# Embedding gathers, pairwise feature dot products and a three-layer MLP

A Trainium2 kernel in raw Bass, and a series of changes to it. Each change is traced through the code, then its result is given.

The kernel scores 512 samples in four blocks of 128: it fetches embedding rows, forms each sample's field-by-field dot products and runs them through a three-layer network. The gpsimd queue gathers 115 of the 118 fetches into the ring `rows`, while the sync and scalar queues load the three `SINGLE` fetches row by row; four small tables are looked up on the tensor engine with one-hot masks. The tensor engine works in pairs of fetches: it transposes into `xt_ps`, multiplies groups into `gram_ps`, and slips in lookups and MLP stages, while the vector and scalar engines follow behind it and copy PSUM results to SBUF. The last block's MLP runs in four sets of 32 samples, the later ones after the pair loop. Explicit semaphores order the engines against one another, including in the use of each of the eight PSUM banks.

## The inputs

The reference program's inputs, by name, type and shape:

~~~text
dense_ctx: float32 [512, 16]
ids: int32 [512, 32]
tbl_0: float32 [12500, 256]
tbl_1: float32 [1000, 256]
tbl_2: float32 [1000, 256]
tbl_3: float32 [1250, 256]
tbl_4: float32 [12500, 256]
tbl_5: float32 [12500, 256]
tbl_6: float32 [12500, 256]
tbl_7: float32 [1000, 256]
tbl_8: float32 [12500, 256]
tbl_9: float32 [1000, 256]
tbl_10: float32 [1250, 256]
tbl_11: float32 [1250, 256]
tbl_12: float32 [1000, 256]
tbl_13: float32 [1250, 256]
tbl_14: float32 [1000, 256]
tbl_15: float32 [1000, 256]
tbl_16: float32 [12500, 256]
tbl_17: float32 [1250, 256]
tbl_18: float32 [12500, 256]
tbl_19: float32 [1250, 256]
tbl_20: float32 [12500, 256]
tbl_21: float32 [1250, 256]
tbl_22: float32 [1250, 256]
tbl_23: float32 [1000, 256]
tbl_24: float32 [1000, 256]
tbl_25: float32 [1250, 256]
tbl_26: float32 [1250, 256]
tbl_27: float32 [1250, 256]
tbl_28: float32 [1250, 256]
tbl_29: float32 [1250, 256]
tbl_30: float32 [1000, 256]
tbl_31: float32 [1000, 256]
W_top1: float32 [512, 512]
b_top1: float32 [512]
W_top2: float32 [512, 256]
b_top2: float32 [256]
W_top3: float32 [256, 1]
~~~

## The kernel

This version passes the check below.

~~~python
from contextlib import ExitStack
import concourse.bass as bass
from concourse import mybir
F32 = mybir.dt.float32
I32 = mybir.dt.int32
U8 = mybir.dt.uint8
ALU = mybir.AluOpType
ACT = mybir.ActivationFunctionType
P = 128
FIELDS = 32
QUADS = P // FIELDS
BATCH = 512
DIM = 256
CHUNKS = DIM // P
GROUPS = BATCH // QUADS
SLOTS = FIELDS // QUADS
H1 = 512
H2 = 256
N1 = H1 // P
N2 = H2 // P
DENSE = 16
ROW_BYTES = DIM * 4
BLOCK = 128
BLOCKS = BATCH // BLOCK
BLOCK_GROUPS = BLOCK // QUADS
HOTS = (0, 4, 4, 2)
HOT = max(HOTS)
HOT_CHUNKS = 8
HOT_BATCH = BATCH - BLOCK
UNIT = tuple((l, b) for b in range(BLOCKS - 1) for l in range(HOT - HOTS[b + 1], HOT))
UNITS = len(UNIT)
UNIT_STEPS = HOT_CHUNKS * CHUNKS
MASKS = 3
COLD = tuple(FIELDS - hot for hot in HOTS)
OWN = tuple(QUADS * cold for cold in COLD)
BLOCK_FETCHES = tuple(BLOCK_GROUPS - hot for hot in HOTS)
FIRST_FETCH = tuple(sum(BLOCK_FETCHES[:b]) for b in range(BLOCKS))
FETCHES = sum(BLOCK_FETCHES)
PAIRS = FETCHES // 2
RING = 24
PARTS = tuple((BLOCK_GROUPS * b + first, BLOCK_GROUPS * b + end) for b in range(BLOCKS)
              for first, end in (((0, 16), (16, 32)) if b < BLOCKS - 2 else
                                 ((0, 16), (16, 24), (24, 32)) if b < BLOCKS - 1 else
                                 ((0, 8), (8, 16), (16, 24), (24, 32))))
SET = 32
SETS = BLOCK // SET
FIRST_SET = len(PARTS) - SETS
HALF = FIELDS // 2
FOURS = HALF // QUADS
PACKED = FOURS + 1
ALONE = ((3, 15, 0), (2, 11, 60))
MOVED = ((1, 7, 20, 0), (0, 3, 24, 1))
DENSE_ALONE = 104
MOVES = len(ALONE) + len(MOVED)
SINGLE = (43, 83, 109)
SP_ROWS = 320
ACT_ROWS = P * len(SINGLE) - SP_ROWS
ACT_ROW_PAIRS = range(10, 42)
LOAD = 32
GATHERED = tuple(n for n in range(FETCHES) if n not in SINGLE)
FIRST_IDLE_PASSES = (26, 36)
WIDE = H2 // QUADS
TAIL = H2 + WIDE
SETS_AT = {52: ("h1", 0), 53: ("turn", 0), 54: ("h2", 0), 55: ("h1", 1), 56: ("turn", 1), 57: ("h2", 1)}
def block_of(fetch):
    return max(b for b in range(BLOCKS) if fetch >= FIRST_FETCH[b])
def group_of(fetch):
    b = block_of(fetch)
    return BLOCK_GROUPS * b + fetch - FIRST_FETCH[b]
def groups_by(pair):
    fetch = 2 * pair + 2
    return group_of(fetch) if fetch < FETCHES else GROUPS
def last_pair(b):
    return (FIRST_FETCH[b] + BLOCK_FETCHES[b]) // 2 - 1
def dots_by_pair():
    at = {}
    for part, (_, end) in enumerate(PARTS[:-1]):
        ready = next(pair for pair in range(PAIRS) if groups_by(pair) >= end)
        if part >= FIRST_SET:
            first, pieces = ready + 1, ((0, 4), (4, 8))
        elif end == BLOCK_GROUPS * (BLOCKS - 1):
            first, pieces = ready + 2, ((0, 8),)
        elif end == BLOCK_GROUPS * (BLOCKS - 1) - 8:
            first, pieces = ready + 2, ((0, 4), (4, 8))
        else:
            first, pieces = ready + 2, ((0, 2), (2, 4), (4, 6), (6, 8))
        for i, piece in enumerate(pieces):
            at.setdefault(first + i, []).append((part, piece))
    return at
DOTS_AT = dots_by_pair()
MOVE_AT = {**{20 + n: ((0, n),) for n in range(MOVES)}, **{34 + n: ((1, n),) for n in range(MOVES)},
           45: ((2, 0), (2, 1)), 46: ((2, 2), (2, 3))}
def mlp_stages():
    at = {}
    for n in range(2 * N1):
        at.setdefault(26 + n, []).append(("h1", 0, n // 2, n % 2, 2))
    for m in range(N2):
        at.setdefault(35 + m, []).append(("h2", 0, m))
    at.setdefault(38, []).append(("y", 0))
    for n in range(N1):
        at.setdefault(40 + n, []).append(("h1", 1, n // 2, n % 2, 2))
    for m in range(2, N1):
        at.setdefault(42 + m, []).append(("h1", 1, m, 0, 1))
    for m in range(N2):
        at.setdefault(47, []).append(("h2", 1, m))
    at.setdefault(48, []).append(("y", 1))
    for m in range(N1):
        at.setdefault(48 + m, []).append(("h1", 2, m, 0, 1))
    for m in range(N2):
        at.setdefault(53, []).append(("h2", 2, m))
    at.setdefault(54, []).append(("y", 2))
    return at
MLP_AT = mlp_stages()
def lookups_by_pair():
    at = {}
    pair = 1
    for unit in range(UNITS):
        first = 0
        for steps in (5, 5, 6) if unit in (0, 1, 2, 7) else (3, 3, 3, 3, 4) if unit > 7 else (4, 4, 4, 4):
            at[pair] = (unit, first, first + steps)
            first += steps
            pair += 1
    return at
LOOKUP_AT = lookups_by_pair()
UNIT_END = {unit: pair for pair, (unit, _, end) in LOOKUP_AT.items() if end == UNIT_STEPS}
FIRST_USE = {l: min(n for n, (table, _) in enumerate(UNIT) if table == l) for l, _ in UNIT}
UNIT_START = {unit: pair for pair, (unit, first, _) in LOOKUP_AT.items() if first == 0}
TAIL_AT = 17
LOAD_AT = {TAIL_AT: ("tail",), 1: ("table", 1, 0), 2: ("table", 1, 1), 4: ("table", 2, 0), 5: ("table", 2, 1), 6: ("ids", 1),
           7: ("table", 3, 0), 8: ("table", 3, 1), 9: ("ids", 2),
           **{10 + n: ("w1_packed", n) for n in range(PACKED)}, 16: ("w2",),
           **{24 + n: ("w1", n) for n in range(SLOTS)}}
def tower_kernel(nc, ids, single_ids, hot_ids, hot_tables, tables, dense, w1, w1_packed, w2, vectors, tail, y):
    with ExitStack() as ctx:
        def sb(name, shape, dt=F32):
            return ctx.enter_context(nc.sbuf_tensor(name, shape, dt))
        def psum(name, shape):
            return ctx.enter_context(nc.psum_tensor(name, shape, F32))
        def sem(name):
            return ctx.enter_context(nc.semaphore(name))
        ids_sb = sb("ids_sb", [P, 2, FETCHES], I32)
        idx = sb("idx", [P, FETCHES], I32)
        ident = sb("ident", [P, P])
        rows = sb("rows", [P, RING, DIM])
        single_sb = sb("single_sb", [1, 2, SP_ROWS + ACT_ROWS], I32)
        row_at = sb("row_at", [1, SP_ROWS + ACT_ROWS], I32)
        single_rows = sb("single_rows", [P, len(SINGLE), DIM])
        hot_ids_sb = sb("hot_ids_sb", [P, BLOCKS - 1, HOT, BLOCK], I32)
        hot_number_i = sb("hot_number_i", [P, HOT_CHUNKS], I32)
        hot_number = sb("hot_number", [P, HOT_CHUNKS])
        hot_sb = sb("hot_sb", [P, HOT, HOT_CHUNKS, DIM])
        mask = sb("mask", [P, MASKS, HOT_CHUNKS, BLOCK])
        hot_xt = sb("hot_xt", [P, CHUNKS, HOT_BATCH, HOT])
        xt = sb("xt", [P, 2, CHUNKS, 2, QUADS, FIELDS])
        last_xt = sb("last_xt", [P, BLOCKS - 1, CHUNKS, HOT, QUADS, FIELDS])
        z = sb("z", [P, SLOTS, BATCH])
        z_alone = sb("z_alone", [P, BATCH - BLOCK])
        w1_sb = sb("w1_sb", [P, SLOTS, H1])
        w1_packed_sb = sb("w1_packed_sb", [P, PACKED, H1])
        w2_sb = sb("w2_sb", [P, N1, H2])
        vec_sb = sb("vec_sb", [P, N1 + 2 * N2])
        h1 = sb("h1", [P, N1, BLOCK])
        tail_sb = sb("tail_sb", [P, TAIL])
        set_sums = sb("set_sums", [P, SETS, P])
        set_h1 = sb("set_h1", [P, SETS, QUADS, SET])
        set_terms = sb("set_terms", [P, SETS, WIDE])
        set_parts = sb("set_parts", [P, SETS])
        first_row = sb("first_row", [P, SET])
        adder = sb("adder", [P, SET])
        h2 = sb("h2", [P, N2, BLOCK])
        y_row = sb("y_row", [1, BATCH])
        single_u8 = single_rows[:].bitcast(U8)
        tables_u8 = tables.rearrange("r d -> (r d)").bitcast(U8)
        b1 = vec_sb[:, 0:N1]
        b2 = vec_sb[:, N1:N1 + N2]
        w3 = vec_sb[:, N1 + N2:N1 + 2 * N2]
        b2_row = tail_sb[:, 0:H2]
        w3_wide = tail_sb[:, H2:TAIL]
        xt_ps = psum("xt_ps", [P, 2, CHUNKS, 2, P])
        gram_ps = psum("gram_ps", [P, 3, 16, FIELDS])
        hot_ps = psum("hot_ps", [P, 4, BLOCK])
        act_ps = psum("act_ps", [P, 4, BLOCK])
        dve_ps = psum("dve_ps", [P, 4, BLOCK])
        h1_ps = [act_ps[:, 0, :], dve_ps[:, 0, :], act_ps[:, 1, :], dve_ps[:, 1, :]]
        h2_ps = [act_ps[:, 2, :], dve_ps[:, 2, :]]
        y_ps = dve_ps[0:1, 3, :]
        last_ps = [xt_ps[:, PAIRS % 2, 0, 0, :], hot_ps[:, 0, :]]
        last_shared_ps = [xt_ps[:, PAIRS % 2, 0:1, 0:1, OWN[-1]:P], hot_ps[:, 0:1, OWN[-1]:P].unsqueeze(1)]
        last_banks = [gram_ps[:, n].rearrange("p a b -> p (a b)")[:, 0:P]
                      for n in ((len(PARTS) - 2) % 3, (len(PARTS) - 3) % 3)]
        set_sum_ps = [hot_ps[:, 2, :]] * (SETS - 1) + [last_banks[0]]
        set_turned_ps = [hot_ps[:, 3, :]] * (SETS - 1) + [last_banks[1]]
        set_h2_ps = [act_ps[:, 3, 0:WIDE]] * (SETS - 1) + [dve_ps[:, 0, 0:WIDE]]
        set_y_ps = [xt_ps[0:1, n // (SETS - 1), 0, 0, SET * n:SET * (n + 1)] for n in range(SETS)]
        ids_loaded = sem("ids_loaded")
        single_loaded = sem("single_loaded")
        hot_ids_loaded = [sem(f"hot_ids_loaded_{n}") for n in range(BLOCKS - 1)]
        hot_loaded = [[sem(f"hot_loaded_{l}_{n}") for n in range(2)] for l in range(HOT)]
        dense_loaded = sem("dense_loaded")
        w1_loaded = sem("w1_loaded")
        w1_packed_loaded = sem("w1_packed_loaded")
        z_zeroed = sem("z_zeroed")
        dense_alone_loaded = sem("dense_alone_loaded")
        moved = [sem(f"moved_{b}") for b in range(BLOCKS - 1)]
        w2_loaded = sem("w2_loaded")
        vec_loaded = sem("vec_loaded")
        idx_ready = sem("idx_ready")
        row_summed = sem("row_summed")
        row_at_ready = sem("row_at_ready")
        ident_zeroed = sem("ident_zeroed")
        ident_ready = sem("ident_ready")
        numbered = sem("numbered")
        number_ready = sem("number_ready")
        mask_ready = sem("mask_ready")
        looked_up = sem("looked_up")
        hot_copied = sem("hot_copied")
        rows_landed = [sem(f"rows_landed_{n}") for n in range(RING)]
        single_landed = [sem(f"single_landed_{n}") for n in range(len(SINGLE))]
        transposed = sem("transposed")
        xt_ready = sem("xt_ready")
        xt_last_dve = sem("xt_last_dve")
        xt_last_act = sem("xt_last_act")
        hot_placed = sem("hot_placed")
        hot_placed_last = sem("hot_placed_last")
        gram_done = sem("gram_done")
        adder_ready = sem("adder_ready")
        tail_loaded = sem("tail_loaded")
        set_summed = sem("set_summed")
        set_copied = sem("set_copied")
        last_copied_dve = sem("last_copied_dve")
        set_turned = sem("set_turned")
        set_h1_act = sem("set_h1_act")
        last_h1_dve = sem("last_h1_dve")
        set_h2_done = sem("set_h2_done")
        set_parts_dve = sem("set_parts_dve")
        set_y_done = sem("set_y_done")
        z_dve = sem("z_dve")
        z_act = sem("z_act")
        h1_done = sem("h1_done")
        h1_act = sem("h1_act")
        h1_dve = sem("h1_dve")
        h2_done = sem("h2_done")
        h2_act = sem("h2_act")
        h2_dve = sem("h2_dve")
        y_done = sem("y_done")
        y_copied = sem("y_copied")
        y_stored = sem("y_stored")
        z_by_quad = z[:].rearrange("p s (g q) -> p q g s", q=QUADS)
        def copy_dots(copy, quads, part, piece):
            first, end = PARTS[part]
            for q, jq in [(q, jq) for q in quads for jq in range(QUADS)][piece[0]:piece[1]]:
                if first < BLOCK_GROUPS * (BLOCKS - 1):
                    last = copy(
                        z_by_quad[FIELDS * jq:FIELDS * (jq + 1), q, first:end, :].rearrange(
                            "p g (h s) -> p g h s", s=FOURS),
                        gram_ps[FIELDS * q:FIELDS * (q + 1), part % 3, 0:end - first, :].rearrange(
                            "p g (h j s) -> p j g h s", j=QUADS, s=FOURS)[:, jq])
                    continue
                lo = 1 if jq == 0 else 0
                last = copy(
                    z_by_quad[FIELDS * jq:FIELDS * (jq + 1), q, first:end, lo:SLOTS],
                    gram_ps[FIELDS * q:FIELDS * (q + 1), part % 3, 0:end - first, SLOTS * jq + lo:SLOTS * (jq + 1)])
            return last
        def copy_own(copy, pair, places):
            bank = pair % 2
            if block_of(2 * pair) == 0:
                return copy(xt[:, bank, :, places].rearrange("p k l q f -> p (k l q f)"),
                            xt_ps[:, bank, :, places].rearrange("p k l r -> p (k l r)"))
            b = block_of(2 * pair)
            return copy(xt[:, bank, :, places].rearrange("p k l q f -> p (k l) q f")[:, :, :, 0:COLD[b]],
                        xt_ps[:, bank, :, places, 0:OWN[b]].rearrange("p k l (q f) -> p (k l) q f", q=QUADS))
        def copy_shared(copy, fetch, ps, chunks, count):
            b = block_of(fetch)
            field = fetch - FIRST_FETCH[b]
            to = last_xt[:, b - 1, chunks, 0:HOTS[b]].rearrange("p k g q f -> p k (g q) f")
            return copy(to[:, :, :, field:field + count].rearrange("p k s f -> p k f s"), ps)
        def place_hot(copy, pair):
            s = QUADS * group_of(2 * pair) - BLOCK
            b = block_of(2 * pair)
            return copy(xt[:, pair % 2].rearrange("p k l q f -> p k (l q) f")[:, :, :, COLD[b]:FIELDS],
                        hot_xt[:, :, s:s + 2 * QUADS, HOT - HOTS[b]:HOT])
        def place_hot_last(copy, b):
            s = BLOCK * b - QUADS * HOTS[b]
            return copy(last_xt[:, b - 1, :, 0:HOTS[b]].rearrange("p k g q f -> p k (g q) f")[:, :, :, COLD[b]:FIELDS],
                        hot_xt[:, :, s:s + QUADS * HOTS[b], HOT - HOTS[b]:HOT])
        def fetch_rows(engine, kind, lo, hi):
            _, starts = nc.values_load_multi_w_load_instructions(
                row_at[:, lo:hi], engines=[kind], min_val=0, max_val=(tables.shape[0] - 1) * ROW_BYTES,
                skip_runtime_bounds_check_because="each DMA checks its own address against the table's end")
            for n, start in enumerate(starts):
                at, p = divmod(lo + n, P)
                yield engine.dma_start(single_u8[p:p + 1, at, :], tables_u8[bass.ds(start, ROW_BYTES)]
                                       ).then_inc(single_landed[at], 16)
        block = ctx.enter_context(nc.Block())
        @block.sync
        def _(sp):
            sp.dma_start(ids_sb[:], ids).then_inc(ids_loaded, 16)
            sp.dma_start(single_sb[:], single_ids).then_inc(single_loaded, 16)
            sp.wait_ge(row_at_ready, 1)
            for lo in range(0, SP_ROWS, LOAD):
                for _ in fetch_rows(sp, mybir.EngineType.SP, lo, min(lo + LOAD, SP_ROWS)):
                    pass
            sp.wait_ge(y_copied, BLOCKS + 1)
            sp.dma_start(y.rearrange("b o -> o b"), y_row[:]).then_inc(y_stored, 16)
            sp.wait_ge(y_stored, 16)
        @block.gpsimd
        def _(pool):
            nc.gpsimd.iota(hot_number_i[:], pattern=[[1, HOT_CHUNKS]], base=0,
                           channel_multiplier=HOT_CHUNKS).then_inc(numbered, 1)
            nc.gpsimd.memset(ident[:], 0.0).then_inc(ident_zeroed, 1)
            pool.wait_ge(ident_zeroed, 1)
            nc.gpsimd.affine_select(out=ident[:], in_=ident[:], compare_op=ALU.not_equal, fill=1.0,
                                    base=0, pattern=[[-1, P]], channel_multiplier=1).then_inc(ident_ready, 1)
            pool.wait_ge(idx_ready, 1)
            for n, fetch in enumerate(GATHERED):
                if n == RING:
                    pool.wait_ge(idx_ready, 2)
                if n >= RING:
                    pool.wait_ge(transposed, GATHERED[n - RING] + 1)
                pool.indirect_dma_start(rows[:, n % RING, :], None, tables,
                                        bass.IndirectOffsetOnAxis(idx[:, fetch:fetch + 1], 0)
                                        ).then_inc(rows_landed[n % RING], 16)
        @block.tensor
        def _(pe):
            def fetched(fetch):
                if fetch in SINGLE:
                    n = SINGLE.index(fetch)
                    pe.wait_ge(single_landed[n], 16 * P)
                    return single_rows[:, n, :]
                n = GATHERED.index(fetch)
                pe.wait_ge(rows_landed[n % RING], 16 * (n // RING + 1))
                return rows[:, n % RING, :]
            def transpose_fetch(fetch):
                x = fetched(fetch)
                for k in range(CHUNKS):
                    last = nc.tensor.transpose(xt_ps[:, fetch // 2 % 2, k, fetch % 2, :], x[:, P * k:P * (k + 1)],
                                               ident[:])
                last.then_inc(transposed, 1)
            def gram_group(g, group_xt):
                part = max(n for n in range(len(PARTS)) if g >= PARTS[n][0])
                at = g - PARTS[part][0]
                if at == 0 and part >= 3:
                    pe.wait_ge(z_dve, part - 2)
                    pe.wait_ge(z_act, part - 2)
                for k in range(CHUNKS):
                    for q in range(QUADS):
                        x = group_xt[:, k, q, :]
                        last = nc.tensor.matmul(gram_ps[FIELDS * q:FIELDS * (q + 1), part % 3, at, :],
                                                x, x, start=(k == 0), stop=(k == CHUNKS - 1))
                last.then_inc(gram_done, 1)
            def gram_fetch(fetch):
                gram_group(group_of(fetch), xt[:, fetch // 2 % 2, :, fetch % 2])
            def gram_last(b):
                pe.wait_ge(hot_placed_last, b)
                for n in range(HOTS[b]):
                    gram_group(BLOCK_GROUPS * (b + 1) - HOTS[b] + n, last_xt[:, b - 1, :, n])
            def wait_placed(pair):
                if block_of(2 * pair) > 0:
                    pe.wait_ge(hot_placed, pair - last_pair(0))
            def gram_pair(pair):
                pe.wait_ge(xt_ready, pair + 1)
                wait_placed(pair)
                for place in range(2):
                    gram_fetch(2 * pair + place)
                b = block_of(2 * pair)
                if b and pair == last_pair(b):
                    gram_last(b)
            def look_up(unit, first, end):
                l, b = UNIT[unit]
                for step in range(first, end):
                    k, c = divmod(step, HOT_CHUNKS)
                    if step == 0:
                        pe.wait_ge(mask_ready, unit + 1)
                        if unit:
                            pe.wait_ge(hot_copied, unit)
                    if unit == FIRST_USE[l] and k == 0 and c % (HOT_CHUNKS // 2) == 0:
                        pe.wait_ge(hot_loaded[l][2 * c // HOT_CHUNKS], 16)
                    last = nc.tensor.matmul(hot_ps[:, k, :], hot_sb[:, l, c, P * k:P * (k + 1)],
                                            mask[:, unit % MASKS, c, :],
                                            start=(c == 0), stop=(c == HOT_CHUNKS - 1))
                if end == UNIT_STEPS:
                    last.then_inc(looked_up, 1)
            def idle(passes):
                for _ in range(passes):
                    nc.tensor.transpose(hot_ps[:, 0, :], ident[:], ident[:])
            def h1_part(b, m, n, count):
                if n == 0:
                    if m == 0 and b:
                        pe.wait_ge(h2_act, b)
                    elif m == 1 and b:
                        pe.wait_ge(y_copied, b)
                    elif m >= 2:
                        pe.wait_ge(h1_dve if m % 2 else h1_act, 2 * b + 1)
                if n == 0 and m == 0:
                    parts = sum(end <= BLOCK_GROUPS * (b + 1) for _, end in PARTS)
                    pe.wait_ge(z_dve, parts)
                    pe.wait_ge(z_act, parts)
                    if b == 0:
                        pe.wait_ge(dense_alone_loaded, 16)
                        pe.wait_ge(w1_packed_loaded, 16 * PACKED)
                    pe.wait_ge(moved[b], 16 * MOVES)
                middle = PACKED - PACKED // count
                for s in range(middle * n, PACKED if n == count - 1 else middle):
                    samples = slice(BLOCK * b, BLOCK * (b + 1))
                    last = nc.tensor.matmul(h1_ps[m], w1_packed_sb[:, s, P * m:P * (m + 1)],
                                            z[:, FOURS + s, samples] if s < FOURS else z_alone[:, samples],
                                            start=(s == 0), stop=(s == PACKED - 1))
                if n == count - 1:
                    last.then_inc(h1_done, 1)
            def set_h1_sums(n):
                if n == 0:
                    pe.wait_ge(dense_loaded, 16)
                    pe.wait_ge(w1_loaded, 16 * SLOTS)
                    pe.wait_ge(hot_copied, UNITS)
                elif n < SETS - 1:
                    pe.wait_ge(set_h1_act, n)
                pe.wait_ge(z_dve, FIRST_SET + n + 1)
                pe.wait_ge(z_act, FIRST_SET + n + 1)
                first = BLOCK * (BLOCKS - 1) + SET * n
                for s in range(SLOTS):
                    for m in range(N1):
                        last = nc.tensor.matmul(set_sum_ps[n][SET * m:SET * (m + 1), :], z[:, s, first:first + SET],
                                                w1_sb[:, s, P * m:P * (m + 1)],
                                                start=(s == 0), stop=(s == SLOTS - 1))
                last.then_inc(set_summed, 1)
            def set_turn(n):
                if n == SETS - 1:
                    pe.wait_ge(last_copied_dve, 1)
                else:
                    pe.wait_ge(set_copied, n + 1)
                nc.tensor.transpose(set_turned_ps[n], set_sums[:, n, :], ident[:]).then_inc(set_turned, 1)
            def set_h2(n):
                if n == 0:
                    pe.wait_ge(tail_loaded, 16)
                    pe.wait_ge(adder_ready, 1)
                    pe.wait_ge(h2_act, BLOCKS - 1)
                elif n == SETS - 1:
                    pe.wait_ge(y_copied, BLOCKS - 1)
                else:
                    pe.wait_ge(set_parts_dve, n)
                for t in range(QUADS):
                    nc.tensor.matmul(set_h2_ps[n][SET * t:SET * (t + 1), :], first_row[:],
                                     b2_row[:, WIDE * t:WIDE * (t + 1)], start=True, stop=False)
                if n == SETS - 1:
                    pe.wait_ge(last_h1_dve, 1)
                else:
                    pe.wait_ge(set_h1_act, n + 1)
                for k in range(N1):
                    for t in range(QUADS):
                        last = nc.tensor.matmul(set_h2_ps[n][SET * t:SET * (t + 1), :], set_h1[:, n, k, :],
                                                w2_sb[:, k, WIDE * t:WIDE * (t + 1)],
                                                start=False, stop=(k == N1 - 1))
                last.then_inc(set_h2_done, 1)
            def set_y(n):
                pe.wait_ge(set_parts_dve, n + 1)
                nc.tensor.matmul(set_y_ps[n], set_parts[:, n:n + 1], adder[:]).then_inc(set_y_done, 1)
            def set_at(pair):
                if pair in SETS_AT:
                    kind, n = SETS_AT[pair]
                    if kind == "h1":
                        set_h1_sums(n)
                    elif kind == "turn":
                        set_turn(n)
                    else:
                        set_h2(n)
            def h2_part(b, m):
                if b == 0:
                    pe.wait_ge(w2_loaded, 16)
                pe.wait_ge(h1_act, 2 * b + 2)
                for k in (0, 2, 1, 3):
                    if m == 0 and k % 2:
                        pe.wait_ge(h1_dve, 2 * b + k // 2 + 1)
                    last = nc.tensor.matmul(h2_ps[m], w2_sb[:, k, P * m:P * (m + 1)],
                                            h1[:, k, :], start=(k == 0), stop=(k == N1 - 1))
                last.then_inc(h2_done, 1)
            def y_all(b):
                if b == 0:
                    pe.wait_ge(vec_loaded, 16)
                pe.wait_ge(h2_dve, b + 1)
                for m in reversed(range(N2)):
                    if m == 0:
                        pe.wait_ge(h2_act, b + 1)
                    last = nc.tensor.matmul(y_ps, w3[:, m:m + 1], h2[:, m, :],
                                            start=(m == N2 - 1), stop=(m == 0))
                last.then_inc(y_done, 1)
            def mlp_at(pair):
                for kind, *what in MLP_AT.get(pair, ()):
                    if kind == "h1":
                        h1_part(*what)
                    elif kind == "h2":
                        h2_part(*what)
                    else:
                        y_all(*what)
            pe.wait_ge(ident_ready, 1)
            idle(FIRST_IDLE_PASSES[0])
            for place in range(2):
                transpose_fetch(place)
            idle(FIRST_IDLE_PASSES[1])
            for pair in range(1, PAIRS - 1):
                for place in range(2):
                    transpose_fetch(2 * pair + place)
                gram_pair(pair - 1)
                if pair in LOOKUP_AT:
                    look_up(*LOOKUP_AT[pair])
                mlp_at(pair)
                set_at(pair)
            gram_pair(PAIRS - 2)
            transpose_fetch(FETCHES - 2)
            x = fetched(FETCHES - 1)
            pe.wait_ge(set_h1_act, 2)
            for k in range(CHUNKS):
                last = nc.tensor.transpose(last_ps[k], x[:, P * k:P * (k + 1)], ident[:])
            last.then_inc(transposed, 1)
            pe.wait_ge(xt_ready, PAIRS)
            wait_placed(PAIRS - 1)
            gram_fetch(FETCHES - 2)
            pe.wait_ge(xt_last_dve, 1)
            pe.wait_ge(xt_last_act, 1)
            gram_fetch(FETCHES - 1)
            gram_last(BLOCKS - 1)
            set_h1_sums(SETS - 2)
            set_h1_sums(SETS - 1)
            set_turn(SETS - 2)
            set_turn(SETS - 1)
            set_y(0)
            set_y(1)
            set_h2(SETS - 2)
            set_h2(SETS - 1)
            set_y(SETS - 2)
            set_y(SETS - 1)
        def last_own(copy, k):
            return copy(xt[:, (PAIRS - 1) % 2, k, 1, :, 0:COLD[-1]],
                        last_ps[k][:, 0:OWN[-1]].rearrange("p (q f) -> p q f", q=QUADS))
        def last_shared(copy, k):
            return copy_shared(copy, FETCHES - 1, last_shared_ps[k], slice(k, k + 1), 1)
        @block.vector
        def _(dve):
            dve.wait_ge(ids_loaded, 16)
            for lo, hi in ((0, RING + 1), (RING + 1, FETCHES)):
                nc.vector.tensor_tensor(idx[:, lo:hi], ids_sb[:, 0, lo:hi], ids_sb[:, 1, lo:hi],
                                        ALU.add).then_inc(idx_ready, 1)
            dve.wait_ge(single_loaded, 16)
            nc.vector.tensor_tensor(row_at[:], single_sb[:, 0, :], single_sb[:, 1, :],
                                    ALU.add).then_inc(row_summed, 1)
            dve.wait_ge(row_summed, 1)
            nc.vector.tensor_scalar(row_at[:], row_at[:], ROW_BYTES, None, ALU.mult).then_inc(row_at_ready, 1)
            nc.vector.memset(z_alone[:], 0.0).then_inc(z_zeroed, 1)
            nc.vector.memset(z[0:FIELDS, 0, BATCH - BLOCK:BATCH], 1.0).then_inc(z_zeroed, 1)
            dve.wait_ge(numbered, 1)
            nc.vector.tensor_copy(hot_number[:], hot_number_i[:]).then_inc(number_ready, 1)
            def make_mask(unit):
                l, b = UNIT[unit]
                if unit == 0:
                    dve.wait_ge(number_ready, 1)
                if unit == 0 or b != UNIT[unit - 1][1]:
                    dve.wait_ge(hot_ids_loaded[b], 16)
                if unit >= MASKS:
                    dve.wait_ge(looked_up, unit - MASKS + 1)
                for c in range(HOT_CHUNKS):
                    last = nc.vector.tensor_scalar(mask[:, unit % MASKS, c, :],
                                                   hot_ids_sb[:, b, l, :],
                                                   hot_number[:, c:c + 1], None, ALU.is_equal)
                last.then_inc(mask_ready, 1)
            def copy_pair(pair):
                dve.wait_ge(transposed, 2 * pair + 2)
                if block_of(2 * pair):
                    copy_shared(nc.vector.tensor_copy, 2 * pair, xt_ps[:, pair % 2, :, :, OWN[block_of(2 * pair)]:P],
                                slice(0, CHUNKS), 2)
                copy_own(nc.vector.tensor_copy, pair, slice(0, 2)).then_inc(xt_ready, 1)
            def dots(part, piece):
                dve.wait_ge(gram_done, PARTS[part][1])
                last = copy_dots(nc.vector.tensor_copy, (0, 1), part, piece)
                if piece[1] == 8:
                    last.then_inc(z_dve, 1)
            def h1_relu(b, m):
                dve.wait_ge(h1_done, N1 * b + m + 1)
                nc.vector.tensor_scalar(h1[:, m, :], h1_ps[m], b1[:, m:m + 1], 0.0,
                                        ALU.add, ALU.max).then_inc(h1_dve, 1)
            def h2_relu(b):
                dve.wait_ge(h2_done, N2 * b + 2)
                nc.vector.tensor_scalar(h2[:, 1, :], h2_ps[1], b2[:, 1:2], 0.0,
                                        ALU.add, ALU.max).then_inc(h2_dve, 1)
            def y_copy(b):
                dve.wait_ge(y_done, b + 1)
                nc.vector.tensor_copy(y_row[:, BLOCK * b:BLOCK * (b + 1)], y_ps).then_inc(y_copied, 1)
            def set_sum_terms(n):
                if n == 0:
                    dve.wait_ge(tail_loaded, 16)
                dve.wait_ge(set_h2_done, n + 1)
                nc.vector.scalar_tensor_tensor(set_terms[:, n, :], set_h2_ps[n], 0.0, w3_wide, ALU.max, ALU.mult,
                                               accum_out=set_parts[:, n:n + 1]).then_inc(set_parts_dve, 1)
            def mlp_behind(pair):
                if SETS_AT.get(pair - 1, ("", 0))[0] == "h2":
                    set_sum_terms(SETS_AT[pair - 1][1])
                for kind, b, *what in MLP_AT.get(pair - 1, ()):
                    if kind == "h1" and what[0] % 2 and what[1] == what[2] - 1:
                        h1_relu(b, what[0])
                    elif kind == "h2" and what[0] == 1:
                        h2_relu(b)
                    elif kind == "y":
                        y_copy(b)
            for pair in range(PAIRS - 1):
                if pair == 2:
                    dve.wait_ge(vec_loaded, 16)
                mlp_behind(pair)
                copy_pair(pair)
                if pair == 0:
                    make_mask(0)
                    make_mask(1)
                for unit in range(2, UNITS):
                    if pair == UNIT_START[unit] - 2:
                        make_mask(unit)
                for part, piece in DOTS_AT.get(pair, ()):
                    dots(part, piece)
                if pair == UNIT_END[UNITS - 1]:
                    dve.wait_ge(ident_ready, 1)
                    for q in range(QUADS):
                        here = slice(SET * q, SET * (q + 1))
                        nc.vector.tensor_copy(adder[here, :], ident[here, here])
                    nc.vector.tensor_copy(first_row[:], ident[:, 0:1].to_broadcast([P, SET])
                                          ).then_inc(adder_ready, 1)
            part = len(PARTS) - 1
            dve.wait_ge(transposed, FETCHES - 1)
            copy_shared(nc.vector.tensor_copy, FETCHES - 2, xt_ps[:, (PAIRS - 1) % 2, :, 0:1, OWN[-1]:P],
                        slice(0, CHUNKS), 1)
            copy_own(nc.vector.tensor_copy, PAIRS - 1, slice(0, 1)).then_inc(xt_ready, 1)
            dve.wait_ge(transposed, FETCHES)
            last_own(nc.vector.tensor_copy, 0)
            last_shared(nc.vector.tensor_copy, 0).then_inc(xt_last_dve, 1)
            dots(part, (0, 8))
            set_sum_terms(1)
            n = SETS - 1
            dve.wait_ge(set_summed, SETS)
            nc.vector.tensor_copy(set_sums[:, n, :], set_sum_ps[n]).then_inc(last_copied_dve, 1)
            dve.wait_ge(set_turned, SETS)
            nc.vector.tensor_scalar(set_h1[:, n].rearrange("p m s -> p (m s)"), set_turned_ps[n], 0.0, None,
                                    ALU.max).then_inc(last_h1_dve, 1)
            set_sum_terms(SETS - 2)
            set_sum_terms(SETS - 1)
            first = BLOCK * (BLOCKS - 1)
            for half, (lo, hi) in enumerate(((0, SETS - 1), (SETS - 1, SETS))):
                dve.wait_ge(set_y_done, hi)
                nc.vector.tensor_copy(y_row[:, first + SET * lo:first + SET * hi],
                                      xt_ps[0:1, half, 0, 0, SET * lo:SET * hi]).then_inc(y_copied, 1)
        @block.scalar
        def _(act):
            hot_by_row = hot_tables.rearrange("l (p c) d -> l p c d", c=HOT_CHUNKS)
            def load_table(l, n):
                half = slice(n * HOT_CHUNKS // 2, (n + 1) * HOT_CHUNKS // 2)
                act.dma_start(hot_sb[:, l, half, :], hot_by_row[l, :, half, :]).then_inc(hot_loaded[l][n], 16)
            def load_ids(b):
                act.dma_start(hot_ids_sb[:, b].rearrange("p l n -> p (l n)"),
                              hot_ids[b:b + 1, :].to_broadcast([P, HOT * BLOCK])
                              ).then_inc(hot_ids_loaded[b], 16)
            act.wait_ge(ids_loaded, 16)
            load_ids(0)
            act.wait_ge(rows_landed[0], 16)
            load_table(UNIT[0][0], 0)
            load_table(UNIT[0][0], 1)
            act.dma_start(vec_sb[:], vectors).then_inc(vec_loaded, 16)
            act.wait_ge(z_zeroed, 1)
            act.dma_start(z_alone[DENSE_ALONE:DENSE_ALONE + DENSE, :], dense[0:DENSE, 0:BATCH - BLOCK]).then_inc(dense_alone_loaded, 16)
            act.wait_ge(z_zeroed, 2)
            act.dma_start(z[0:DENSE, 0, BATCH - BLOCK:BATCH], dense[0:DENSE, BATCH - BLOCK:BATCH]
                          ).then_inc(dense_loaded, 16)
            def move_dots(b, n):
                if n == 0:
                    parts = sum(end <= BLOCK_GROUPS * (b + 1) for _, end in PARTS)
                    act.wait_ge(z_dve, parts)
                    act.wait_ge(z_act, parts)
                samples = slice(BLOCK * b, BLOCK * (b + 1))
                if n < len(ALONE):
                    quad, count, first = ALONE[n]
                    to = z_alone[first:first + count * FOURS, samples]
                else:
                    quad, count, first, to_quad = MOVED[n - len(ALONE)]
                    first += FIELDS * to_quad
                    to = z[first:first + count, FOURS:SLOTS, samples]
                act.dma_start(to, z[FIELDS * quad:FIELDS * quad + count, 0:FOURS, samples]).then_inc(moved[b], 16)
            def load_at(pair):
                if pair in LOAD_AT:
                    kind, *what = LOAD_AT[pair]
                    act.wait_ge(transposed, 2 * pair)
                    if kind == "table":
                        load_table(*what)
                    elif kind == "ids":
                        load_ids(*what)
                    elif kind == "w1_packed":
                        act.dma_start(w1_packed_sb[:, what[0], :], w1_packed[:, what[0], :]
                                      ).then_inc(w1_packed_loaded, 16)
                    elif kind == "w1":
                        act.dma_start(w1_sb[:, what[0], :], w1[:, what[0], :]).then_inc(w1_loaded, 16)
                    elif kind == "tail":
                        act.dma_start(tail_sb[:], tail).then_inc(tail_loaded, 16)
                    else:
                        act.dma_start(w2_sb[:], w2.rearrange("(k p) n -> p k n", p=P)).then_inc(w2_loaded, 16)
            def all_rows():
                for lo in range(SP_ROWS, SP_ROWS + ACT_ROWS, LOAD):
                    yield from fetch_rows(act, mybir.EngineType.Activation, lo,
                                          min(lo + LOAD, SP_ROWS + ACT_ROWS))
            rows_left = all_rows()
            def some_rows(pair):
                if pair in ACT_ROW_PAIRS:
                    if pair == ACT_ROW_PAIRS[0]:
                        act.wait_ge(row_at_ready, 1)
                    for _ in range(ACT_ROWS // len(ACT_ROW_PAIRS)):
                        next(rows_left)
            def copy_looked_up(unit):
                l, b = UNIT[unit]
                act.wait_ge(looked_up, unit + 1)
                nc.scalar.copy(hot_xt[:, :, BLOCK * b:BLOCK * (b + 1), l], hot_ps[:, 0:CHUNKS, :]
                               ).then_inc(hot_copied, 1)
            def copy_set(n):
                act.wait_ge(set_summed, n + 1)
                nc.scalar.copy(set_sums[:, n, :], set_sum_ps[n]).then_inc(set_copied, 1)
            def set_relu(n):
                act.wait_ge(set_turned, n + 1)
                nc.scalar.activation(set_h1[:, n].rearrange("p m s -> p (m s)"), set_turned_ps[n],
                                     ACT.Relu).then_inc(set_h1_act, 1)
            def place(pair):
                if block_of(2 * pair):
                    act.wait_ge(hot_copied, sum(HOTS[:block_of(2 * pair) + 1]))
                    act.wait_ge(gram_done, groups_by(pair - 2))
                    place_hot(nc.scalar.copy, pair).then_inc(hot_placed, 1)
                    b = block_of(2 * pair)
                    if 2 * pair == FIRST_FETCH[b]:
                        place_hot_last(nc.scalar.copy, b).then_inc(hot_placed_last, 1)
            def dots(part, piece):
                act.wait_ge(gram_done, PARTS[part][1])
                last = copy_dots(nc.scalar.copy, (2, 3), part, piece)
                if piece[1] == 8:
                    last.then_inc(z_act, 1)
            def h1_relu(b, m, wait=True):
                if wait:
                    act.wait_ge(h1_done, N1 * b + m + 1)
                nc.scalar.activation(h1[:, m, :], h1_ps[m], ACT.Relu, bias=b1[:, m:m + 1]).then_inc(h1_act, 1)
            def h2_relu(b):
                act.wait_ge(h2_done, N2 * b + 1)
                nc.scalar.activation(h2[:, 0, :], h2_ps[0], ACT.Relu, bias=b2[:, 0:1]).then_inc(h2_act, 1)
            def mlp_behind(pair):
                for kind, b, *what in MLP_AT.get(pair - 1, ()):
                    if kind == "h1" and what[0] % 2 == 0 and what[1] == what[2] - 1:
                        h1_relu(b, what[0])
                    elif kind == "h2" and what[0] == 0:
                        h2_relu(b)
                if pair - 1 in SETS_AT:
                    kind, n = SETS_AT[pair - 1]
                    if kind == "h1":
                        copy_set(n)
                    elif kind == "turn":
                        set_relu(n)
            for pair in range(PAIRS - 1):
                mlp_behind(pair)
                for unit in range(UNITS):
                    if UNIT_END[unit] == pair - 1:
                        copy_looked_up(unit)
                place(pair + 1)
                if pair == 2:
                    act.wait_ge(vec_loaded, 16)
                for part, piece in DOTS_AT.get(pair, ()):
                    dots(part, piece)
                for b, n in MOVE_AT.get(pair, ()):
                    move_dots(b, n)
                load_at(pair)
                some_rows(pair)
            part = len(PARTS) - 1
            act.wait_ge(transposed, FETCHES)
            last_own(nc.scalar.copy, 1)
            last_shared(nc.scalar.copy, 1).then_inc(xt_last_act, 1)
            dots(part, (0, 8))
            copy_set(SETS - 2)
            set_relu(SETS - 2)
def interaction_weights(w_top1, b_top1, order):
    import numpy as np
    out = np.zeros((QUADS, FIELDS, SLOTS, w_top1.shape[1]), w_top1.dtype)
    number = np.zeros((FIELDS, FIELDS), np.int64)
    i, j = np.triu_indices(FIELDS, k=1)
    number[i, j] = number[j, i] = np.arange(len(i))
    out[j // SLOTS, i, j % SLOTS] = w_top1[number[order[i], order[j]]]
    out[0, :DENSE, 0] = w_top1[len(i):]
    out[0, DENSE, 0] = b_top1
    return out.reshape(P, SLOTS, -1)
def packed_weights(w_top1, order):
    import numpy as np
    out = np.zeros((P, PACKED, w_top1.shape[1]), w_top1.dtype)
    number = np.zeros((FIELDS, FIELDS), np.int64)
    i, j = np.triu_indices(FIELDS, k=1)
    number[i, j] = number[j, i] = np.arange(len(i))
    alone = {quad: first for quad, _, first in ALONE}
    free = {quad: FIELDS * to + first for quad, _, first, to in MOVED}
    for a, b in zip(i, j):
        h, quad, s = b // HALF, b % HALF // FOURS, b % FOURS
        if h:
            at = (FIELDS * quad + a, s)
        elif quad in free:
            at = (free[quad] + a, s)
        else:
            at = (alone[quad] + FOURS * a + s, FOURS)
        out[at] = w_top1[number[order[a], order[b]]]
    out[DENSE_ALONE:DENSE_ALONE + DENSE, FOURS] = w_top1[len(i):]
    return out
def kernel(**inputs):
    import numpy as np
    import concourse.bacc as bacc
    from concourse.bass_utils import run_bass_kernel_spmd
    a = {name: np.asarray(x) for name, x in inputs.items()}
    tables = [a[f"tbl_{f}"] for f in range(FIELDS)]
    starts = np.cumsum([0] + [len(t) for t in tables[:-1]]).astype(np.int32)
    by_size = sorted(range(FIELDS), key=lambda f: len(tables[f]))
    order = np.array(sorted(by_size[HOT:]) + by_size[:HOT])
    sample = np.zeros((P, FETCHES), np.int64)
    field = np.zeros((P, FETCHES), np.int64)
    for fetch in range(FETCHES):
        b = block_of(fetch)
        width, own = COLD[b], OWN[b]
        sample[:own, fetch] = QUADS * group_of(fetch) + np.arange(own) // width
        field[:own, fetch] = order[np.arange(own) % width]
        sample[own:, fetch] = BLOCK * (b + 1) - (P - own) + np.arange(P - own)
        field[own:, fetch] = order[fetch - FIRST_FETCH[b]] if b else 0
    ids = np.stack([a["ids"][sample, field], starts[field]], axis=1)
    dense = np.zeros((FIELDS, BATCH), a["dense_ctx"].dtype)
    dense[:DENSE] = a["dense_ctx"].T
    arrays = {
        "ids": np.ascontiguousarray(ids),
        "single_ids": np.ascontiguousarray(ids[:, :, list(SINGLE)].transpose(1, 2, 0).reshape(1, 2, -1)),
        "hot_ids": np.ascontiguousarray(
            a["ids"][BLOCK:, order[FIELDS - HOT:]].reshape(BLOCKS - 1, BLOCK, HOT).transpose(0, 2, 1).reshape(BLOCKS - 1, -1)),
        "hot_tables": np.stack([np.concatenate([tables[f], np.zeros((P * HOT_CHUNKS - len(tables[f]), DIM),
                                                                    tables[f].dtype)]) for f in order[FIELDS - HOT:]]),
        "tables": np.concatenate(tables, axis=0),
        "dense": dense,
        "w1": interaction_weights(a["W_top1"], a["b_top1"], order),
        "w1_packed": packed_weights(a["W_top1"], order),
        "w2": np.ascontiguousarray(a["W_top2"]),
        "vectors": np.ascontiguousarray(np.concatenate(
            [a[n].reshape(-1, P) for n in ("b_top1", "b_top2", "W_top3")], axis=0).T),
    }
    tail = np.zeros((P, TAIL), a["b_top2"].dtype)
    tail[0, :H2] = a["b_top2"]
    tail[:, H2:] = np.repeat(a["W_top3"].reshape(QUADS, WIDE), SET, axis=0)
    arrays["tail"] = tail
    nc = bacc.Bacc("TRN2", target_bir_lowering=False, num_devices=1)
    args = [nc.dram_tensor(name, x.shape, mybir.dt.from_np(x.dtype), kind="ExternalInput").ap()
            for name, x in arrays.items()]
    y = nc.dram_tensor("y", (BATCH, 1), F32, kind="ExternalOutput").ap()
    tower_kernel(nc, *args, y)
    run = run_bass_kernel_spmd(nc, [arrays], core_ids=[0])
    return run.results[0]["y"]
~~~

## The check

Each version is built for the chip and then run in the instruction-level simulator with its race detector on. The run must end, and the outputs must be finite and agree with the reference within bounds. A version can fail by a data race (a PSUM bank conflict among them), a semaphore race, a deadlock, NaN or inf, wrong values, a read of memory that it has not written, or a refusal by the build. The simulator fills memory that was never written with NaN and refuses most reads of bytes that still belong to an earlier tile.

## Change 1, to the kernel above

~~~diff
--- before.py
+++ after.py
@@ -188,10 +188,10 @@
         last_shared_ps = [xt_ps[:, PAIRS % 2, 0:1, 0:1, OWN[-1]:P], hot_ps[:, 0:1, OWN[-1]:P].unsqueeze(1)]
         last_banks = [gram_ps[:, n].rearrange("p a b -> p (a b)")[:, 0:P]
                       for n in ((len(PARTS) - 2) % 3, (len(PARTS) - 3) % 3)]
-        set_sum_ps = [hot_ps[:, 2, :]] * (SETS - 1) + [last_banks[0]]
-        set_turned_ps = [hot_ps[:, 3, :]] * (SETS - 1) + [last_banks[1]]
-        set_h2_ps = [act_ps[:, 3, 0:WIDE]] * (SETS - 1) + [dve_ps[:, 0, 0:WIDE]]
-        set_y_ps = [xt_ps[0:1, n // (SETS - 1), 0, 0, SET * n:SET * (n + 1)] for n in range(SETS)]
+        set_sum_ps = [hot_ps[:, 2, :], hot_ps[:, 3, :], hot_ps[:, 1, :], last_banks[0]]
+        set_turned_ps = [act_ps[:, 3, :]] * (SETS - 1) + [last_banks[1]]
+        set_h2_ps = [dve_ps[:, n % 2, 0:WIDE] for n in range(SETS)]
+        set_y_ps = [y_ps[:, SET * n:SET * (n + 1)] for n in range(SETS)]
         ids_loaded = sem("ids_loaded")
         single_loaded = sem("single_loaded")
         hot_ids_loaded = [sem(f"hot_ids_loaded_{n}") for n in range(BLOCKS - 1)]
~~~

The change assigns new PSUM regions to set_sum_ps, set_turned_ps, set_h2_ps and set_y_ps, drawing on hot_ps, act_ps, dve_ps and y_ps, and leaves the instructions and waits as they were. Two things are to be checked: whether set_h2's waits order its writes to dve_ps after the last reads of the bytes they replace, and whether the closing copies into y_row read the bytes that set_y writes.

`set_h2(0)` writes `dve_ps[:, 0, 0:WIDE]`, last read by the vector `h1_relu(2, 1)`; `h2_part(2, 0)` has already waited for `h1_dve` at 5 and 6. `set_h2(2)` waits for `set_parts_dve` at 2, so no bytes are replaced too early. `set_h2(3)`, though, waits only for `y_copied` at 3 and `last_h1_dve`, so it can write the bank that `set_sum_terms(2)` reads. The closing copies read `xt_ps[0:1, half, 0, 0, ...]`, while `set_y` now writes `y_ps` in `dve_ps`. Both faults lie after the pair loop.

Pair 53 is met first. `act_ps` is one 2048-byte bank; it holds `h2_ps[0]` at `act_ps[:, 2, :]` and now `set_turned_ps[0]` at `act_ps[:, 3, :]`. The tensor queue issues `h2_part(2, 0)`, `h2_part(2, 1)`, then `set_turn(0)`, whose one wait is `set_copied` at 1. The scalar `h2_relu(2)` waits only for `h2_done` at 5, which `h2_part(2, 0)` supplies.

The transpose can therefore write the bank during the relu's read. The Trainium skill's page "PSUM — Partial Sum Buffer" counts that as a collision even at disjoint columns.

Verdict: it fails with a data race.

Result: the version failed with a data race.

~~~text
PsumBankConflict: PSUM bank conflict (core 0): Activation READ(act_ps) and the earlier PE WRITE(act_ps) both use PSUM bank 6, partitions 0-31, and nothing orders them: the earlier instruction is PE instruction #1471 and engine Activation is only synchronized with PE instructions through #1466. Two engines may not access one 2048-byte PSUM bank within the same 32-partition quadrant at the same time, reads included and whether or not their bytes overlap (here partitions 0-127 on PE and 0-127 on Activation): the bank is one single-ported RAM per partition and the hardware does not arbitrate. On trn2 the NEFF runs to completion and NRT reports TRAINIUM_NC_ERROR_TYPE_PSUM_COLLISION (NRT_EXEC_COMPLETED_WITH_ERR, code 1004), a colliding read can return corrupted data and a colliding Activation or DVE write is mostly dropped; measured for every pairing of a PE write, an Activation read or write and a DVE read or write in one block, clean across quadrants and across banks. Order the two with a semaphore wait, or put them on different banks. (neuron-cc's scheduler fences such pairs, in a pass concourse does not run; Tile serializes the accesses to each PSUM bank.)
[cut]
~~~

## Change 2, to the kernel above

~~~diff
--- before.py
+++ after.py
@@ -412,8 +412,6 @@
                     pe.wait_ge(dense_loaded, 16)
                     pe.wait_ge(w1_loaded, 16 * SLOTS)
                     pe.wait_ge(hot_copied, UNITS)
-                elif n < SETS - 1:
-                    pe.wait_ge(set_h1_act, n)
                 pe.wait_ge(z_dve, FIRST_SET + n + 1)
                 pe.wait_ge(z_act, FIRST_SET + n + 1)
                 first = BLOCK * (BLOCKS - 1) + SET * n
@@ -424,20 +422,19 @@
                                                 start=(s == 0), stop=(s == SLOTS - 1))
                 last.then_inc(set_summed, 1)
             def set_turn(n):
+                pe.wait_ge(set_copied, n + 1)
                 if n == SETS - 1:
                     pe.wait_ge(last_copied_dve, 1)
-                else:
-                    pe.wait_ge(set_copied, n + 1)
+                elif n:
+                    pe.wait_ge(set_h1_act, n)
                 nc.tensor.transpose(set_turned_ps[n], set_sums[:, n, :], ident[:]).then_inc(set_turned, 1)
             def set_h2(n):
                 if n == 0:
                     pe.wait_ge(tail_loaded, 16)
                     pe.wait_ge(adder_ready, 1)
-                    pe.wait_ge(h2_act, BLOCKS - 1)
-                elif n == SETS - 1:
-                    pe.wait_ge(y_copied, BLOCKS - 1)
-                else:
-                    pe.wait_ge(set_parts_dve, n)
+                    pe.wait_ge(h1_dve, 2 * (BLOCKS - 1))
+                if n >= 2:
+                    pe.wait_ge(set_parts_dve, n - 1)
                 for t in range(QUADS):
                     nc.tensor.matmul(set_h2_ps[n][SET * t:SET * (t + 1), :], first_row[:],
                                      b2_row[:, WIDE * t:WIDE * (t + 1)], start=True, stop=False)
@@ -446,12 +443,16 @@
                 else:
                     pe.wait_ge(set_h1_act, n + 1)
                 for k in range(N1):
+                    if n == SETS - 1 and k == N1 // 2:
+                        pe.wait_ge(set_h1_act, n + 1)
                     for t in range(QUADS):
                         last = nc.tensor.matmul(set_h2_ps[n][SET * t:SET * (t + 1), :], set_h1[:, n, k, :],
                                                 w2_sb[:, k, WIDE * t:WIDE * (t + 1)],
                                                 start=False, stop=(k == N1 - 1))
                 last.then_inc(set_h2_done, 1)
             def set_y(n):
+                if n == 0:
+                    pe.wait_ge(y_copied, BLOCKS - 1)
                 pe.wait_ge(set_parts_dve, n + 1)
                 nc.tensor.matmul(set_y_ps[n], set_parts[:, n:n + 1], adder[:]).then_inc(set_y_done, 1)
             def set_at(pair):
@@ -507,7 +508,6 @@
             gram_pair(PAIRS - 2)
             transpose_fetch(FETCHES - 2)
             x = fetched(FETCHES - 1)
-            pe.wait_ge(set_h1_act, 2)
             for k in range(CHUNKS):
                 last = nc.tensor.transpose(last_ps[k], x[:, P * k:P * (k + 1)], ident[:])
             last.then_inc(transposed, 1)
@@ -631,17 +631,17 @@
             set_sum_terms(1)
             n = SETS - 1
             dve.wait_ge(set_summed, SETS)
-            nc.vector.tensor_copy(set_sums[:, n, :], set_sum_ps[n]).then_inc(last_copied_dve, 1)
+            nc.vector.tensor_copy(set_sums[:, n, 0:P // 2], set_sum_ps[n][:, 0:P // 2]).then_inc(last_copied_dve, 1)
             dve.wait_ge(set_turned, SETS)
-            nc.vector.tensor_scalar(set_h1[:, n].rearrange("p m s -> p (m s)"), set_turned_ps[n], 0.0, None,
-                                    ALU.max).then_inc(last_h1_dve, 1)
+            nc.vector.tensor_scalar(set_h1[:, n, 0:N1 // 2].rearrange("p m s -> p (m s)"),
+                                    set_turned_ps[n][:, 0:P // 2], 0.0, None, ALU.max).then_inc(last_h1_dve, 1)
             set_sum_terms(SETS - 2)
             set_sum_terms(SETS - 1)
             first = BLOCK * (BLOCKS - 1)
-            for half, (lo, hi) in enumerate(((0, SETS - 1), (SETS - 1, SETS))):
+            for lo, hi in ((0, SETS - 1), (SETS - 1, SETS)):
                 dve.wait_ge(set_y_done, hi)
-                nc.vector.tensor_copy(y_row[:, first + SET * lo:first + SET * hi],
-                                      xt_ps[0:1, half, 0, 0, SET * lo:SET * hi]).then_inc(y_copied, 1)
+                nc.vector.tensor_copy(y_row[:, first + SET * lo:first + SET * hi], y_ps[:, SET * lo:SET * hi]
+                                      ).then_inc(y_copied, 1)
         @block.scalar
         def _(act):
             hot_by_row = hot_tables.rearrange("l (p c) d -> l p c d", c=HOT_CHUNKS)
@@ -710,12 +710,13 @@
                 act.wait_ge(looked_up, unit + 1)
                 nc.scalar.copy(hot_xt[:, :, BLOCK * b:BLOCK * (b + 1), l], hot_ps[:, 0:CHUNKS, :]
                                ).then_inc(hot_copied, 1)
-            def copy_set(n):
+            def copy_set(n, columns=slice(0, P)):
                 act.wait_ge(set_summed, n + 1)
-                nc.scalar.copy(set_sums[:, n, :], set_sum_ps[n]).then_inc(set_copied, 1)
-            def set_relu(n):
+                nc.scalar.copy(set_sums[:, n, columns], set_sum_ps[n][:, columns]).then_inc(set_copied, 1)
+            def set_relu(n, columns=slice(0, N1)):
                 act.wait_ge(set_turned, n + 1)
-                nc.scalar.activation(set_h1[:, n].rearrange("p m s -> p (m s)"), set_turned_ps[n],
+                nc.scalar.activation(set_h1[:, n, columns].rearrange("p m s -> p (m s)"),
+                                     set_turned_ps[n][:, SET * columns.start:SET * columns.stop],
                                      ACT.Relu).then_inc(set_h1_act, 1)
             def place(pair):
                 if block_of(2 * pair):
@@ -769,7 +770,9 @@
             last_shared(nc.scalar.copy, 1).then_inc(xt_last_act, 1)
             dots(part, (0, 8))
             copy_set(SETS - 2)
+            copy_set(SETS - 1, slice(P // 2, P))
             set_relu(SETS - 2)
+            set_relu(SETS - 1, slice(N1 // 2, N1))
 def interaction_weights(w_top1, b_top1, order):
     import numpy as np
     out = np.zeros((QUADS, FIELDS, SLOTS, w_top1.shape[1]), w_top1.dtype)
~~~

The change rearranges the waits in set_h1_sums, set_turn, set_h2 and set_y, splits the last set's copy and relu between two engines, and takes the closing y_row copies from y_ps. Two things are to be checked: whether the closing copies read the bytes that set_y_ps names, and whether each set_h2 waits until set_sum_terms has read the set_h2_ps bytes it overwrites.

The closing copies read `y_ps[:, SET * lo:SET * hi]`, which is `dve_ps[0:1, 3, :]`, while `set_y_ps` still names `xt_ps[0:1, ...]`. `y_row[:, 384:512]` would receive block 2's values from `y_all(2)`: a fault, but in the vector queue's last instructions.

Before `set_h2(0)`, `y_all(2)` waits for `h2_act` at 3. `set_h2(1)` follows `gram_pair(56)`, which waits for `xt_ready` at 57, and `copy_pair(56)` stands behind `set_sum_terms(0)` on the FIFO vector queue. `set_h2(2)` follows `set_y(1)`, which waits for `set_parts_dve` at 2. `set_h2(3)` uses `dve_ps`, freed by `y_copied` at 3 in `set_y(0)`. This place holds.

The split copy decides. `set_sum_ps[3]` is `last_banks[0]`, `gram_ps[:, 0]`, one bank. The vector copy of columns 0 to 63 and the scalar `copy_set(SETS - 1, slice(P // 2, P))` of columns 64 to 127 both wait for `set_summed` at 4 alone. That increment releases both onto all 128 partitions. The Trainium skill's page "PSUM — Partial Sum Buffer" includes read against read among collisions. The split relu repeats this later, since `set_turn(3)` waits for both copies.

Verdict: it fails with a data race.

Result: the version failed with a data race.

~~~text
PsumBankConflict: PSUM bank conflict (core 0): Activation READ(gram_ps) and the earlier DVE READ(gram_ps) both use PSUM bank 2, partitions 0-31, and nothing orders them: the earlier instruction is DVE instruction #299 and engine Activation is only synchronized with DVE instructions through #297. Two engines may not access one 2048-byte PSUM bank within the same 32-partition quadrant at the same time, reads included and whether or not their bytes overlap (here partitions 0-127 on DVE and 0-127 on Activation): the bank is one single-ported RAM per partition and the hardware does not arbitrate. On trn2 the NEFF runs to completion and NRT reports TRAINIUM_NC_ERROR_TYPE_PSUM_COLLISION (NRT_EXEC_COMPLETED_WITH_ERR, code 1004), a colliding read can return corrupted data and a colliding Activation or DVE write is mostly dropped; measured for every pairing of a PE write, an Activation read or write and a DVE read or write in one block, clean across quadrants and across banks. Order the two with a semaphore wait, or put them on different banks. (neuron-cc's scheduler fences such pairs, in a pass concourse does not run; Tile serializes the accesses to each PSUM bank.)
[cut]
~~~

## Change 3, to the kernel above

~~~diff
--- before.py
+++ after.py
@@ -52,7 +52,7 @@
 MOVED = ((1, 7, 20, 0), (0, 3, 24, 1))
 DENSE_ALONE = 104
 MOVES = len(ALONE) + len(MOVED)
-SINGLE = (43, 83, 109)
+SINGLE = (43, 83, 111)
 SP_ROWS = 320
 ACT_ROWS = P * len(SINGLE) - SP_ROWS
 ACT_ROW_PAIRS = range(10, 42)
@@ -61,7 +61,9 @@
 FIRST_IDLE_PASSES = (26, 36)
 WIDE = H2 // QUADS
 TAIL = H2 + WIDE
-SETS_AT = {52: ("h1", 0), 53: ("turn", 0), 54: ("h2", 0), 55: ("h1", 1), 56: ("turn", 1), 57: ("h2", 1)}
+FIRST_PAIR = tuple(first // 2 for first in FIRST_FETCH)
+SETS_AT = {PAIRS - n: what for n, what in ((7, ("h1", 0)), (6, ("turn", 0)), (5, ("h2", 0)),
+                                           (4, ("h1", 1)), (3, ("turn", 1)), (2, ("h2", 1)))}
 def block_of(fetch):
     return max(b for b in range(BLOCKS) if fetch >= FIRST_FETCH[b])
 def group_of(fetch):
~~~

The change moves the third entry of SINGLE from fetch 109 to fetch 111, writes the keys of SETS_AT as offsets from PAIRS, and adds the tuple FIRST_PAIR. Two things are to be checked: whether single_ids, GATHERED and fetched agree on the source and semaphore of every fetch, and whether the SETS_AT keys place each set stage at a pair where its waits can be met.

`single_ids` is cut with `list(SINGLE)`, so its third run of 128 holds column 111, and `divmod(lo + n, P)` sends rows 256 to 383 to `single_rows[:, 2]`. The sync queue issues 256 to 319; the scalar queue issues 320 to 383, two per pair in pairs 10 to 41. Each adds 16, giving the 2048 that `fetched(111)` awaits in pair 55. In `GATHERED`, fetches 109, 110 and 112 take positions 107, 108 and 109. Gather and `fetched` both derive slot and count from that position, so they agree.

`PAIRS` is 59, so the keys are 52 to 57. `set_h1_sums(0)` at 52 needs `hot_copied` at 10, and unit 9 ends at pair 38; it needs parts 0 to 7 copied, and part 7 finishes in pair 49. Part 8, for 55, finishes in 53. `copy_set` runs in the `mlp_behind` of scalar pairs 53 and 56, `set_relu` in that of pairs 54 and 57. To enter pair p the scalar queue needs `gram_pair(p - 2)`, issued in tensor pair p - 1, so no wait looks forward. `set_sum_terms(0)` opens vector pair 55, ahead of `set_h2(1)`.

Verdict: it passes the check.

Result: the version passed the check.

## Change 4, to the kernel above

~~~diff
--- before.py
+++ after.py
@@ -452,6 +452,8 @@
                                                 start=False, stop=(k == N1 - 1))
                 last.then_inc(set_h2_done, 1)
             def set_y(n):
+                if n == 0:
+                    pe.wait_ge(y_copied, BLOCKS - 1)
                 pe.wait_ge(set_parts_dve, n + 1)
                 nc.tensor.matmul(set_y_ps[n], set_parts[:, n:n + 1], adder[:]).then_inc(set_y_done, 1)
             def set_at(pair):
@@ -507,7 +509,6 @@
             gram_pair(PAIRS - 2)
             transpose_fetch(FETCHES - 2)
             x = fetched(FETCHES - 1)
-            pe.wait_ge(set_h1_act, 2)
             for k in range(CHUNKS):
                 last = nc.tensor.transpose(last_ps[k], x[:, P * k:P * (k + 1)], ident[:])
             last.then_inc(transposed, 1)
~~~

The change adds a wait on y_copied at the start of set_y(0) and removes the wait on set_h1_act that stood before the last fetch's transposes. Two things are to be checked: whether set_relu(1) has finished reading hot_ps before the transpose into last_ps[1] writes that bank, and whether y_copied can reach BLOCKS - 1 while the tensor queue is held in set_y(0).

`last_ps[1]` is `hot_ps[:, 0, :]`, and `hot_ps` is one bank. The scalar `set_relu(1)` reads `set_turned_ps[1]`, `hot_ps[:, 3, :]`, and raises `set_h1_act` to 2. In tensor pair 57 `set_h2(1)` takes the branch `pe.wait_ge(set_h1_act, n + 1)`, which is 2. `gram_pair(PAIRS - 2)`, fetch 116 and the last fetch's transposes all follow it on that queue. The Trainium skill's page "TensorE: Matmul & The Clock Gate" says matmuls start and complete in program order, and a transpose is one. The write to `hot_ps` therefore begins after the relu's read, and the removed line repeated a wait already passed.

`MLP_AT` puts the three `y` stages at pairs 38, 48 and 54, so the vector queue runs `y_copy` in pairs 39, 49 and 55. The third waits for `y_done` at 3, which `y_all(2)` gives in tensor pair 54. `set_y(0)` stands after the loop, behind `set_turn(SETS - 1)`, which waits for `last_copied_dve`; that copy follows `y_copy(2)` on the FIFO vector queue. `y_copied` is thus already 3 when `set_y(0)` is reached, and nothing circular forms.

Verdict: it passes the check.

Result: the version passed the check.

## Change 5, to the kernel above

~~~diff
--- before.py
+++ after.py
@@ -37,7 +37,7 @@
 FIRST_FETCH = tuple(sum(BLOCK_FETCHES[:b]) for b in range(BLOCKS))
 FETCHES = sum(BLOCK_FETCHES)
 PAIRS = FETCHES // 2
-RING = 24
+RING = 10
 PARTS = tuple((BLOCK_GROUPS * b + first, BLOCK_GROUPS * b + end) for b in range(BLOCKS)
               for first, end in (((0, 16), (16, 32)) if b < BLOCKS - 2 else
                                  ((0, 16), (16, 24), (24, 32)) if b < BLOCKS - 1 else
@@ -621,12 +621,9 @@
                                           ).then_inc(adder_ready, 1)
             part = len(PARTS) - 1
             dve.wait_ge(transposed, FETCHES - 1)
-            copy_shared(nc.vector.tensor_copy, FETCHES - 2, xt_ps[:, (PAIRS - 1) % 2, :, 0:1, OWN[-1]:P],
-                        slice(0, CHUNKS), 1)
             copy_own(nc.vector.tensor_copy, PAIRS - 1, slice(0, 1)).then_inc(xt_ready, 1)
             dve.wait_ge(transposed, FETCHES)
-            last_own(nc.vector.tensor_copy, 0)
-            last_shared(nc.vector.tensor_copy, 0).then_inc(xt_last_dve, 1)
+            last_own(nc.vector.tensor_copy, 0).then_inc(xt_last_dve, 1)
             dots(part, (0, 8))
             set_sum_terms(1)
             n = SETS - 1
@@ -718,7 +715,7 @@
                 nc.scalar.activation(set_h1[:, n].rearrange("p m s -> p (m s)"), set_turned_ps[n],
                                      ACT.Relu).then_inc(set_h1_act, 1)
             def place(pair):
-                if block_of(2 * pair):
+                if HOTS[block_of(2 * pair)]:
                     act.wait_ge(hot_copied, sum(HOTS[:block_of(2 * pair) + 1]))
                     act.wait_ge(gram_done, groups_by(pair - 2))
                     place_hot(nc.scalar.copy, pair).then_inc(hot_placed, 1)
@@ -765,8 +762,7 @@
                 some_rows(pair)
             part = len(PARTS) - 1
             act.wait_ge(transposed, FETCHES)
-            last_own(nc.scalar.copy, 1)
-            last_shared(nc.scalar.copy, 1).then_inc(xt_last_act, 1)
+            last_own(nc.scalar.copy, 1).then_inc(xt_last_act, 1)
             dots(part, (0, 8))
             copy_set(SETS - 2)
             set_relu(SETS - 2)
~~~

The change cuts RING to 10, drops the copy_shared and last_shared calls for the last two fetches, and makes place test HOTS of the pair's block. Two things are to be checked: whether place still increments hot_placed for every pair that wait_placed waits on, and whether every field of last_xt that gram_last(BLOCKS - 1) reads has been written by then.

`HOTS` is (0, 4, 4, 2), so `HOTS[block_of(2 * pair)]` is zero only for block 0, the same blocks that `block_of(2 * pair)` excluded. The scalar loop calls `place` for pairs 1 to 58, and pairs 16 to 58 add 43 to `hot_placed`. `wait_placed(58)` needs 58 - `last_pair(0)` = 58 - 15 = 43, so this place holds. With `RING` at 10, each gather n from 10 on still waits for the transpose of `GATHERED[n - RING]`.

`last_xt[:, 2]` serves block 3. `place_hot_last` writes fields 30 and 31, since `COLD[3]` is 30. Fields 0 to 29 come one per fetch through `copy_shared`, at `field = fetch - FIRST_FETCH[b]` with `FIRST_FETCH[3]` = 88. `copy_pair` covers pairs 44 to 57, fetches 88 to 115, so fields 0 to 27. Fields 28 and 29 belonged to fetches 116 and 117, whose calls are removed.

`gram_last(BLOCKS - 1)` then passes `last_xt[:, 2, :, n]` for n = 0 and 1 to matmuls whose operand `group_xt[:, k, q, :]` spans all 32 fields. Two of the 32 were never written when the matmuls read them.

Verdict: it reads memory that it has not written, or goes out of bounds.

Result: the version read memory that it had not written, or went out of bounds.

~~~text
RuntimeError: Attempt to read data for sbuf tensor last_xt (id: 20) accessed memory that's partially uninitialized
~~~
